# A change to a kernel

A Trainium2 kernel in raw Bass. Each change is traced through the code before it is run; then its result is given, and at the end why.

## The inputs

From the reference program:

~~~python
kernel_name = 'mk_xattn_ffn_d1_seqx_r8_e2d1ea'
~~~

The reference program's inputs, by name, type and shape:

~~~text
x: float32 [4, 256, 128]
ctx_768: float32 [4, 1601, 96]
L0_xattn_Wq: float32 [128, 512]
L0_xattn_Wk: float32 [96, 512]
L0_xattn_Wv: float32 [96, 512]
L0_xattn_Wo: float32 [512, 128]
L0_xattn_bo: float32 [128]
L0_ffn_router_w: float32 [128, 8]
L0_ffn_router_b: float32 [8]
L0_ffn_sw1: float32 [128, 256]
L0_ffn_sb1: float32 [256]
L0_ffn_sw2: float32 [256, 128]
L0_ffn_sb2: float32 [128]
L0_ffn_rw1: float32 [8, 128, 256]
L0_ffn_rb1: float32 [8, 256]
L0_ffn_rw2: float32 [8, 256, 128]
L0_ffn_rb2: float32 [8, 128]
~~~

## The kernel

This version passes the check below. Parts that the changes do not touch are left out, as marked.

~~~python
from contextlib import ExitStack
import concourse.bass as bass
from concourse import mybir
P = 128
WARM = 13
REST_0 = 8
REST_1 = 7
REST_2 = 6
TOP = 2
RING = 4
SCORE_BANKS = 3
LAG = 2
LEAD = 2.5
SLOTS = 7
ALU = mybir.AluOpType
ACT = mybir.ActivationFunctionType
F32 = mybir.dt.float32
F32R = mybir.dt.float32r
AX = mybir.AxisListType
LN_EPS = 1e-5
def key_units(chunks):
    return [list(range(c, min(c + 2, chunks))) for c in range(0, chunks, 2)]
PE_US = {"scores": 0.7, "v": 0.7, "values": 0.43, "max": 0.19, "g": 0.71, "shift": 0.44, "sums": 0.43, "y": 1.75,
         "yt": 0.22, "xt": 0.22, "xn": 0.5, "router": 1.35, "wrow": 0.44}
DVE_US = {"max": 0.51, "g": 1.45, "shift": 0.72, "y": 0.5, "yt": 1.4, "xt": 0.95,
          "xn": 1.5, "router": 0.5, "rank": 2.6, "wrow": 0.7, "stats": 1.0, "quotient": 1.2, "add": 1.2}
EXP_US, COPY_US, TILING_US, HOP_US, ADDED_US = 0.6, 0.6, 0.2, 0.08, 3.0
def plan(batches, pairs, chunks, heads_per_pair, tiles, blocks, halves, experts):
    units = key_units(chunks)
    n_units = len(units)
    order = [(b, p) for b in range(batches) for p in range(pairs)]
    tasks = [("g", 0, 0)]
    n_v0 = 0
    for n, (b, p) in enumerate(order):
        maxima = [("max", b, p, i, t, k) for i in range(heads_per_pair) for t in range(tiles)
                  for k in range(blocks)]
        put = {}
        if n == 1:
            put.update({3: ("stats", 1), 6: ("stats", 2), 9: ("stats", 3)})
        if n == 2:
            put.update({2: ("normal", 1), 4: ("normal", 2), 6: ("normal", 3), 9: ("xn", 0), 11: ("xn", 1)})
        if n and n + 1 < len(order):
            put[len(maxima) // 2 - 1] = ("g",) + order[n + 1]
        for m, task in enumerate(maxima):
            tasks.append(task)
            if n == 0 and m >= 3 and m % 2:
                tasks.append(("v0", n_v0))
                n_v0 += 1
            if m in put:
                tasks.append(put[m])
        if n == 0:
            tasks.insert(8, ("m", 1))
            rest = [("v0", c) for c in range(n_v0, chunks)]
            tasks += rest[:2] + [("shift", b, p)] + rest[2:-2] + [("g",) + order[1]] + rest[-2:]
            start = len(tasks)
    last_max = {t[1:3]: n + 1 for n, t in enumerate(tasks) if t[0] == "max"}
    shifts = order[1:]
    behind = {(1, 2): [("ring", ("y",))], (3, 2): [("ring", ("yt",))], (5, 2): [("norm",)],
              (2, 3): [("ring", ("xt",))], (3, 3): [("ring", ("router",)), ("exp",)],
              (4, 3): [("rank",), ("best",)], (3, 6): [("ring", ("wrow",))]}
    main, held = [], []
    for n, (b, p) in enumerate(order):
        for u, unit in enumerate(units):
            for j, c in enumerate(unit):
                if p == 0 and b:
                    main.append(("ring", ("v", b, c)))
                main.append(("scores", (b, p, u, j)))
                if n and (u, j) in (((4, 0), (4, 1)) if n == 1 else ((0, 1), (1, 1))):
                    main.append(("quotient", order[n - 1] + ((u, j) in ((4, 1), (1, 1)),)))
            if (n, u) == (1, 3):
                main.append(("sums", order[0]))
            if p == 1 and b + 1 < batches and 0 < u <= blocks:
                main.append(("ctx", (b + 1, u - 1)))
            held += [("values", (b, p, u, j)) for j in range(len(unit))]
            if (b, p) == order[-2]:
                main += [("w2", e) for e in range(experts) if e * n_units // experts == u]
            for ago in (2, 3, 6):
                if n < ago:
                    continue
                qb, qp = order[n - ago]
                half = (qb + 1) * halves // batches - 1
                for x in behind.get((u, ago), []):
                    name = x[1][0] if x[0] == "ring" else x[0]
                    if qp == pairs - 1 and name in ("y", "yt", "xt"):
                        main.append(("ring", (name, qb)))
                    elif qp == pairs - 1 and name == "norm":
                        main.append((name, qb))
                    elif qp == pairs - 1 and (qb + 1) % (batches // halves) == 0:
                        main.append(("ring", (name, half)) if x[0] == "ring" else (name, half))
        main += held + [("sums", (b, p))] * (0 < n < len(order) - 1)
        held = []
    def event(task):
        return task if task[0] in ("v0", "stats", "normal", "m") else ("ring", task)
    out, done = [event(t) for t in tasks[:start]], start
    pe = dve = act = 0.0
    free, exp_end, max_end, shift_end, g_end = [0.0] * RING, {}, {}, {}, {}
    n_exp = 0
    index = {w: n for n, w in enumerate(order)}
    split = {0}
    def ready(task):
        return max_end.get(task[1:3], 0.0) if task[0] == "shift" else 0.0
    def put(x):
        nonlocal pe, dve, act
        out.append(x)
        name, w = x[1][0] if x[0] == "ring" else x[0], x[1]
        if x[0] == "ring":
            pe = max(pe, free[-RING], ready(w)) + PE_US[name]
            if name == "v":
                act = max(act, pe + HOP_US) + COPY_US
                free.append(act + HOP_US)
                return
        if name == "sums" and x[0] != "ring":
            pe += PE_US[name]
            return
        if name in DVE_US:
            dve = max(dve, pe + HOP_US) + DVE_US[name] if x[0] == "ring" else dve + DVE_US[name]
        if x[0] == "ring":
            free.append(dve + HOP_US)
        if name == "g":
            g_end[w[1:3]] = dve - DVE_US["g"] / 2 + HOP_US
        if name == "max":
            max_end[w[1:3]] = dve + 0.3
        if name == "shift":
            shift_end[w[1:3]] = dve + HOP_US
    last, apart = None, 0
    v_at = [i for i, x in enumerate(main) if x[0] == "ring" and x[1][0] == "v"] + [len(main) + 9]
    for i, x in enumerate(main):
        kind, w = x
        if v_at[0] <= i:
            v_at.pop(0)
            apart = 0
        if kind == "scores" or kind == "values" and last != "values":
            need = last_max[w[:2]] if kind == "scores" else 0
            n = index[w[0], w[1]] + (w[2] + 1) / n_units + LEAD
            while done < len(tasks) or shifts:
                if shifts and last_max[shifts[0]] <= done:
                    task = ("shift",) + shifts[0]
                    must = kind == "scores" and w[:2] == shifts[0] or last_max[shifts[0]] + 8 <= done
                    if must or max(max_end[shifts[0]], free[-RING]) <= pe and not (v_at[0] - i < 8 and apart):
                        put(("ring", task))
                        apart += 1
                        shifts.pop(0)
                        continue
                if done == len(tasks):
                    break
                task = tasks[done]
                pair = task[1] * pairs + task[2] if len(task) > 2 else 0
                at = free[-RING] if event(task)[0] == "ring" else pe
                if task[0] == "max":
                    at = max(at, g_end.get(task[1:3], 0.0))
                if done >= need and (at > pe or pair > n or task[0] == "max" and task[1] not in split):
                    break
                if done >= need and v_at[0] - i < 8 and apart and event(task)[0] == "ring":
                    break
                apart += event(task)[0] == "ring"
                put(event(task))
                done += 1
        if kind == "scores":
            pe = max(pe, shift_end.get((w[0], w[1]), 0.0), exp_end.get(n_exp - SCORE_BANKS, 0.0)) + PE_US["scores"]
            act = max(act, pe + HOP_US) + EXP_US
            exp_end[n_exp] = act + HOP_US
            n_exp += 1
            out.append(x)
        elif kind == "values":
            if last != "values":
                pe += TILING_US
                dve = max(dve, pe + ADDED_US) + DVE_US["add"]
            pe += PE_US["values"]
            out.append(x)
        else:
            put(x)
            if kind == "ctx" and w[1] == blocks - 1:
                split.add(w[0])
        last = kind
    return out
def expert_order(half, experts):
    return [experts] + list(range(experts)) if half == 0 else list(range(experts)) + [experts]
def plan_experts(experts, chunks, halves, last_pair):
# ... lines 179 to 186 left out
    for h in range(halves):
        for turn, e in enumerate(expert_order(h, experts)):
# ... lines 189 to 196 left out
            weighted = new
            waiting.append(new)
            if len(waiting) > LAG:
                out += [("second", (i, part)) for i in waiting.pop(0) for part in parts[i // per]]
            if h and turn == LAG - 1:
                out.append(("out", (h - 1, None)))
# ... lines 203 to 213 left out
def build(nc, x, ctxT, WqkT, Wv, Wo, bo, router_w, router_b, sw1, sb1, sw2, sb2, rw1, rb1, rw2, rb2, out):
    B, S, D = x.shape
    C, L = ctxT.shape[1:]
    INNER = Wv.shape[1]
    E, _, H = rw1.shape
    DH = 64
    HEADS = INNER // DH
    PAIRS = HEADS // 2
    T = S // P
    NT = B * T
    FULL = L // P
    REST = L - FULL * P
    CH = FULL + 1
    UNITS = key_units(CH)
    NU = len(UNITS)
    ROWC = C
    BLOCKS = 4
    BW = -(-L // BLOCKS)
    BW += BW % 2
    SCALE = float(DH) ** -0.5
    NE = E + 1
    HK = H // P
    HALF = 512
    NHALF = B * S // HALF
    TH = HALF // P
    WLO = 32
# ... lines 240 to 244 left out
    sorts.append([w for w in ring_list if w[0] not in ("v", "back", "spread")])
    nth = {w: k for some in sorts for k, w in enumerate(some)}
    O_BANK = 7
# ... lines 248 to 250 left out
    for n, (kind, w) in enumerate(steps):
# ... lines 252 to 259 left out
    def quarter(i):
        return slice(i * BW, min((i + 1) * BW, L))
    def unit_no(b, p, u):
        return (b * PAIRS + p) * NU + u
    with ExitStack() as ctx:
        def sb(name, shape, dt=F32):
            return ctx.enter_context(nc.sbuf_tensor(name, shape, dt))
        def sem(name):
            return ctx.enter_context(nc.semaphore(name))
# ... lines 269 to 275 left out
        rstd = sb("rstd", [P, NT])
        shift = sb("shift", [P, NT])
        neg_half = sb("neg_half", [P, NT])
        xnT_hi = sb("xnT_hi", [P, B * S], F32R)
# ... lines 280 to 284 left out
        ctxT_hi, ctxT_lo = ctxT_hi_all[0:C + 1], ctxT_lo_all[0:C]
        v_sb = sb("v_sb", [P, CH, INNER])
        g_hi_all = sb("g_hi", [P, 2, HEADS, S], F32R)
        g_lo_all = sb("g_lo", [P, 2, HEADS, S], F32R)
        g_hi, g_lo = g_hi_all[0:C + 1], g_lo_all[0:C]
        early = sb("early", [P, NT * P])
        wqk_sb = early[:, 0:PAIRS * (P + C)]
        by_pair = wqk_sb.rearrange("p (c d) -> p c d", c=PAIRS)
        wqT, wkT = by_pair[:, :, 0:P], by_pair[:, :, P:P + C]
        wv_hi = sb("wv_hi", [C, INNER], F32R)
        wv_lo = sb("wv_lo", [C, INNER], F32R)
        m_all = sb("m", [D, 2, HEADS, C], F32R)
        m_hi, m_lo = m_all[:, 0], m_all[:, 1]
        wo_sb = sb("wo_sb", [P, PAIRS, D])
        maxes = sb("maxes", [P, 2, 2 * T, BLOCKS])
        neg_max = sb("neg_max", [P, 2, 2 * T, C + 1])
        probs = sb("probs", [P, SLOTS, 2, 2 * S])
        wv_sb = probs[0:C, SLOTS - 1, 0, :]
        work = sb("work", [P, 2, 2 * PAIRS * S])
        psum_keys = work[:, 0, :].rearrange("p (a b c) -> p a b c", a=2, b=2)
        ones = sb("ones", [P, DH])
        rden = sb("rden", [P, S])
        oT = work[:, 1, :].rearrange("p (a b c) -> p a b c", a=2, b=PAIRS)
        yT = sb("yT", [P, S])
        bias_rows = sb("bias_rows", [NE * HK + 1, P])
        biasT = sb("biasT", [P, NE * HK + 1])
        w1_sb = work[:].rearrange("p a b -> p (a b)")[:, 0:NE * H].rearrange("p (e h) -> p e h", e=NE)
        w1_hi = sb("w1_hi", [D, NE, H], F32R)
        w1_lo = sb("w1_lo", [D, NE, H], F32R)
        w2_hi = sb("w2_hi", [P, NE, HK, D], F32R)
        w2_sb = raw[:].rearrange("p (e k d) -> p e k d", e=NE, k=HK)
        rw_sb = sb("rw_sb", [D, E])
        rw_hi = sb("rw_hi", [D, E], F32R)
# ... lines 318 to 336 left out
        HID = (B * PAIRS * NU - NU) % SLOTS
        hid = probs[:, HID:HID + 2].rearrange("p a b c -> p (a b) c")
        HIDW = (HID + 2) % SLOTS
# ... lines 340 to 342 left out
        SPLITS = hid_hi.shape[1]
        def w2_lo(e):
            per = L // (HK * D)
            t = (ctxT_hi_all, ctxT_lo_all)[e // per]
            return t[:, B % 2, e % per * HK * D:(e % per + 1) * HK * D].rearrange("p (k d) -> p k d", k=HK)
        ps = ctx.enter_context(nc.psum_tensor("ps", [P, 8, 512], F32))
        def chunk_no(b, p, u, j):
            return (b * PAIRS + p) * CH + UNITS[u][j]
        def s_bank(n):
            return ps[:, n % SCORE_BANKS, :]
        def ring(k):
            return ps[:, ring_banks[k], :]
        o_bank = ps[:, O_BANK, 0:S]
        sums_bank = ps[:, O_BANK, S:2 * S]
        HB = 3
        def out_bank(h, part):
            return ps[:, 3, :] if part is None else ps[:, (O_BANK, 3)[part], 0:S]
        def tokens(h, part):
            return slice(h * HALF, (h + 1) * HALF) if part is None else slice(h * HALF + part * S, h * HALF + part * S + S)
        ctx_hi_ready, ctx_lo_ready = sem("ctx_hi_ready"), sem("ctx_lo_ready")
        wv_hi_ready, w2_hi_ready = sem("wv_hi_ready"), sem("w2_hi_ready")
        g_hi_ready, rden_ready, ranked = sem("g_hi_ready"), sem("rden_ready"), sem("ranked")
        wrow_zero = sem("wrow_zero")
        v_taken = sem("v_taken")
        s_ctx0, s_wqk1 = [sem(f"loaded_ctx0_{i}") for i in range(BLOCKS)], sem("loaded_wqk1")
        s_wqk, s_x0, s_x, s_wv = sem("loaded_wqk"), sem("loaded_x0"), sem("loaded_x"), sem("loaded_wv")
        s_ctx = [sem(f"loaded_ctx{b}") for b in range(B)]
        s_wo, s_bias, s_w1, s_w2 = sem("loaded_wo"), sem("loaded_bias"), sem("loaded_w1"), sem("loaded_w2")
        s_rw, s_b2 = sem("loaded_router"), sem("loaded_b2")
        pool_done = sem("pool_done")
        consts_ready = sem("consts_ready")
        w_split = sem("w_split")
        rstd_ready = sem("rstd_ready")
        var_ready = sem("var_ready")
        dve_done = sem("dve_done")
        setup_filled = sem("setup_filled")
        setup_taken = sem("setup_taken")
        xn0_ready, xn_ready = sem("xn0_ready"), sem("xn_ready")
        s_bias_turned = sem("bias_turned")
        ring_filled = sem("ring_filled")
        ring_taken = sem("ring_taken")
        sums_filled, sums_taken = sem("sums_filled"), sem("sums_taken")
        max_ready = sem("max_ready")
        scores_ready = sem("scores_ready")
        probs_ready = sem("probs_ready")
        values_done = sem("values_done")
# ... lines 389 to 398 left out
        def sums_done(b, p):
            return sums_taken, 2 * (b * PAIRS + p) + 2
        def taken(w):
            if w[0] == "v":
                return v_taken, nth[w] + 1
            if w[0] == "back":
                return out_ready, nth[w] + 1
            if w[0] == "spread":
                return hidw_ready, weighed[items.index((w[1], w[2], HK - 1))]
            return ring_taken, nth[w] + 1
        def activations(n):
            return hid[:, n % 4, :] if items[n][1] == E else hid_w[:, n % 8, :]
        def m_parts(i):
            bank, n = ((0, 1), (2, PAIRS - 1))[i]
            hi, lo = (m.rearrange("p (a two) c -> p two a c", two=2)[:, :, i:i + n, :] for m in (m_hi, m_lo))
            return hi, lo, ps[:, bank:bank + 2, 0:n * C].rearrange("p two (a c) -> p two a c", a=n)
        block = ctx.enter_context(nc.Block())
        items = [(h, e, k) for h in range(NHALF) for e in expert_order(h, E) for k in range(HK)]
        NI = len(items)
        LAST_LO = NI - 2 * HK
# ... lines 419 to 422 left out
        LAST_UNIT = B * PAIRS * NU
        LAST_PAIR = (B - 1, PAIRS - 1)
        HID_UNITS = LAST_UNIT - NU + 2
        HID_SUMS = (B * PAIRS - 1) * (NU - 1) + HID_UNITS - (LAST_UNIT - NU) - 1
        assert HID + 2 <= SLOTS and HIDW + 4 <= SLOTS and (HID_UNITS - 1) % SLOTS == HID + 1
        def adds(pair, u):
            if pair == 0:
                return "pool"
            return "dve" if u == NU - 1 or pair >= B * PAIRS - 2 or pair == B * PAIRS - 3 and u >= 4 else "pool"
        def add_probabilities(ops, engine, then_own, w):
# ... lines 433 to 435 left out
            if u == 0:
                return
            engine.wait_ge(summed, pair * (NU - 1) + u - 1)
            engine.wait_ge(probs_ready, chunk_no(b, p, u, -1) + 1)
            pr = probs[:, n % SLOTS]
            if u == 1:
                if pair >= 2:
                    engine.wait_ge(sums_filled, pair - 1)
                ops.tensor_tensor(acc, probs[:, (n - 1) % SLOTS], pr, ALU.add).then_inc(summed, 1)
            elif u < NU - 1:
# ... lines 446 to 450 left out
        def _(sp):
            xv = x_sb[:].rearrange("p (b j) d -> p b (j d)", j=T)
            xd = x.rearrange("b (p j) d -> p b (j d)", j=T)
            def load_ctx(b):
                if b:
                    sp.wait_ge(ctx_lo_ready, BLOCKS * b)
                for i in range(1 if b else BLOCKS):
                    cs = slice(0, L) if b else quarter(i)
                    sp.dma_start(ctx_raw[:, cs], ctxT[b][:, cs]).then_inc(s_ctx[b] if b else s_ctx0[i], 16)
            sp.dma_start(xv[:, 0:1], xd[:, 0:1]).then_inc(s_x0, 16)
            sp.dma_start(early[:, 0:P + C], WqkT[:, 0:P + C]).then_inc(s_wqk, 16)
            load_ctx(0)
            sp.dma_start(wv_sb, Wv).then_inc(s_wv, 16)
            sp.dma_start(early[:, P + C:PAIRS * (P + C)], WqkT[:, P + C:PAIRS * (P + C)]).then_inc(s_wqk1, 16)
            sp.dma_start(xv[:, 1:B], xd[:, 1:B]).then_inc(s_x, 16)
            sp.dma_start(w1_sb[:, 0:E], rw1.rearrange("e d h -> d e h")).then_inc(s_w1, 16)
            sp.dma_start(w1_sb[:, E], sw1).then_inc(s_w1, 16)
            sp.dma_start(rw_sb[:], router_w).then_inc(s_rw, 16)
            sp.dma_start(rb_sb[:], router_b.rearrange("(o e) -> o e", o=1).to_broadcast([P, E])).then_inc(s_rw, 16)
            sp.dma_start(bias_rows[0:E * HK], rb1.rearrange("e (k p) -> (e k) p", p=P)).then_inc(s_bias, 16)
            sp.dma_start(bias_rows[E * HK:NE * HK], sb1.rearrange("(k p) -> k p", p=P)).then_inc(s_bias, 16)
            sp.dma_start(bias_rows[NE * HK:NE * HK + 1], bo.rearrange("(k p) -> k p", p=P)).then_inc(s_bias, 16)
            sp.dma_start(wo_sb[:], Wo.rearrange("(c p) d -> p c d", p=P)).then_inc(s_wo, 16)
            load_ctx(1)
            sp.wait_ge(pool_done, 4)
            sp.dma_start(b2_rows[0:E], rb2).then_inc(s_b2, 16)
            sp.dma_start(b2_rows[WLO:WLO + E], rb2).then_inc(s_b2, 16)
            sp.dma_start(b2_rows[E:E + 1], sb2.rearrange("(o d) -> o d", o=1)).then_inc(s_b2, 16)
            for b in range(2, B):
                load_ctx(b)
            sp.wait_ge(ctx_lo_ready, BLOCKS * B)
            sp.dma_start(w2_sb[:, 0:E], rw2.rearrange("e (k p) d -> p e k d", p=P)).then_inc(s_w2, 16)
            sp.dma_start(w2_sb[:, E], sw2.rearrange("(k p) d -> p k d", p=P)).then_inc(s_w2, 16)
            n = 0
            for kind, w in steps:
                if kind == "ring" and w[0] == "back":
                    n += 1
                    sp.wait_ge(out_ready, n)
                    t = tokens(*w[1:])
                    b0, b1 = t.start // S, t.stop // S
                    sp.dma_start(out[b0:b1].rearrange("b (p j) d -> p b (j d)", j=T),
                                 out_sb[:, b0 * T:b1 * T, :].rearrange("p (b j) d -> p b (j d)", j=T)
                                 ).then_inc(s_out, 16)
            sp.wait_ge(s_out, 16 * n)
        @block.gpsimd
        def _(pool):
            g = nc.gpsimd
            done = [0]
            def own(ins):
                done[0] += 1
                ins.then_inc(pool_done, 1)
            def then_own(ins):
                own(ins)
                pool.wait_ge(pool_done, done[0])
            def inverse_roots(tiles, round_no):
                pool.wait_ge(var_ready, round_no)
                if round_no == 1:
                    g.tensor_tensor(rstd[:, tiles], veps[:, tiles], neg_half[:, tiles], ALU.pow).then_inc(rstd_ready, 1)
                    return
                then_own(g.tensor_scalar(veps[:, tiles], mv[:, tiles, 1], LN_EPS, None, ALU.add))
                then_own(g.tensor_tensor(rstd[:, tiles], veps[:, tiles], neg_half[:, tiles], ALU.pow))
                then_own(g.tensor_tensor(shift[:, tiles], mv[:, tiles, 0], rstd[:, tiles], ALU.mult))
                g.tensor_scalar(shift[:, tiles], shift[:, tiles], -1.0, None, ALU.mult).then_inc(rstd_ready, 1)
            own(g.memset(ones[:], 1.0))
            own(g.memset(neg_half[:], -0.5))
# ... lines 516 to 521 left out
            def low_part(b, i):
                pool.wait_ge(ctx_hi_ready, BLOCKS * b + i + 1)
                cs = quarter(i)
                g.tensor_tensor(ctxT_lo[:, b % 2, cs], ctx_raw[:, cs], ctxT_hi[0:C, b % 2, cs].bitcast(F32),
                                ALU.subtract).then_inc(ctx_lo_ready, 1)
            low_part(0, 0)
            pool.wait_ge(s_wv, 16)
# ... lines 529 to 582 left out
        def _(act):
            def high_part(b, i):
                act.wait_ge(s_ctx[b] if b else s_ctx0[i], 16)
                if b >= 2:
                    act.wait_ge(scores_ready, chunk_no(b - 1, 0, 0, 0))
                cs = quarter(i)
                nc.scalar.copy(ctxT_hi[0:C, b % 2, cs], ctx_raw[:, cs]).then_inc(ctx_hi_ready, 1)
            def normal(src, tiles, round_no):
                act.wait_ge(rstd_ready, round_no)
                for t in tiles:
                    ins = nc.scalar.activation(xn[:, t, :], src[:, t, :], ACT.Identity, bias=shift[:, t:t + 1],
                                               scale=rstd[:, t:t + 1])
                ins.then_inc(xn_ready, 1)
# ... lines 596 to 605 left out
            for kind, w in steps:
# ... lines 607 to 614 left out
                elif kind == "norm":
                    if w == 0:
                        act.wait_ge(*taken(("xn", 1)))
                    normal(x1, range(w * T, (w + 1) * T), B + w + 1)
                elif kind == "ring" and w[0] == "v":
# ... lines 620 to 624 left out
                elif kind == "w2":
                    if w == 0:
                        act.wait_ge(s_w2, 32)
                        act.wait_ge(scores_ready, chunk_no(B - 1, 0, 0, 0))
                    nc.scalar.copy(w2_hi[:, w], w2_sb[:, w]).then_inc(w2_hi_ready, 1)
                elif kind == "v0":
                    rows = P if w < FULL else REST
                    act.wait_ge(v0_filled, w + 1)
                    nc.scalar.copy(v_sb[0:rows, w, :], ps[0:rows, w % 2, :]).then_inc(v0_taken, 1)
                elif kind == "scores":
                    n, u, j = unit_no(*w[:3]), w[2], w[3]
                    act.wait_ge(scores_ready, chunk_no(*w) + 1)
                    if n == SLOTS - 1:
                        act.wait_ge(w_split, 1)
                    if n >= SLOTS and j == 0:
                        act.wait_ge(values_done, n - SLOTS + 1)
                        pair, uu = (n - SLOTS) // NU, (n - SLOTS) % NU
                        act.wait_ge(summed, pair * (NU - 1) + max(uu, 1))
                    rows = P if UNITS[u][j] < FULL else REST
                    nc.scalar.activation(probs[0:rows, n % SLOTS, j, :], s_bank(chunk_no(*w))[0:rows, :], ACT.Exp,
# ... lines 645 to 654 left out
                elif kind == "split":
                    n = w
                    if n == 0:
                        act.wait_ge(scores_ready, B * PAIRS * CH)
                    if n >= SPLITS:
                        act.wait_ge(w2_done, n - SPLITS + 1)
# ... lines 661 to 681 left out
        def _(dve):
            v = nc.vector
            count = [0]
            def then_own(ins):
                count[0] += 1
                ins.then_inc(dve_done, 1)
                dve.wait_ge(dve_done, count[0])
            def halves(hi, lo, src, signal):
                then_own(v.tensor_copy(hi, src))
                v.tensor_tensor(lo, src, hi.bitcast(F32), ALU.subtract).then_inc(signal, 1)
            def moments(src, tiles):
                for t in tiles:
                    ins = v.bn_stats(stats[:, t, :], src[:, t, :])
                then_own(ins)
                for t in tiles:
                    ins = v.bn_aggr(mv[:, t, :], stats[:, t, :])
                return ins
            def quotient(b, p, i):
                pair, q = b * PAIRS + p, slice(i * P, i * P + P)
                dve.wait_ge(sums_filled, pair + 1)
                v.reciprocal(rden[:, q], sums_bank[:, q]).then_inc(rden_ready, 1)
                dve.wait_ge(rden_ready, 2 * pair + i + 1)
                v.tensor_tensor(oT[:, b % 2, p, q], o_bank[:, q], rden[:, q], ALU.mult).then_inc(sums_taken, 1)
            dve.wait_ge(s_x0, 16)
# ... lines 706 to 718 left out
            for kind, w in steps:
# ... lines 720 to 729 left out
                if kind == "ring" and w[0] != "v":
# ... lines 731 to 741 left out
                    elif w[0] == "g":
                        hs = slice(2 * w[2], 2 * w[2] + 2)
                        gv = src[0:C, :].rearrange("p (h s) -> p h s", h=2)
                        hi = g_hi[0:C, b % 2, hs, :]
                        v.tensor_copy(hi, gv).then_inc(g_hi_ready, 1)
                        dve.wait_ge(g_hi_ready, b * PAIRS + w[2] + 1)
                        v.tensor_tensor(g_lo[:, b % 2, hs, :], gv, hi.bitcast(F32), ALU.subtract
                                        ).then_inc(ring_taken, 1)
                    elif w[0] == "max":
                        _, b, p, i, t, blk = w
                        v.tensor_reduce(maxes[:, p % 2, i * T + t, blk:blk + 1], src[:, 0:BW], AX.X,
                                        ALU.max).then_inc(ring_taken, 1)
                        if (i, t, blk) == (1, T - 1, BLOCKS - 1):
                            dve.wait_ge(*taken(w))
                            v.tensor_reduce(neg_max[:, p % 2, :, C], maxes[:, p % 2, :, :], AX.X, ALU.max,
                                            negate=True).then_inc(max_ready, 1)
                    elif w[0] == "shift":
                        p = w[2]
                        v.tensor_copy(g_hi[C:C + 1, b % 2, 2 * p:2 * p + 2, :],
                                      src[C:C + 1, :].rearrange("p (h s) -> p h s", h=2)).then_inc(ring_taken, 1)
                    elif w[0] == "y":
                        v.tensor_scalar(yT[:], src[:, 0:S], biasT[:, NE * HK:NE * HK + 1], None,
                                        ALU.add).then_inc(ring_taken, 1)
                    elif w[0] == "yt":
                        tiles = range(b * T, (b + 1) * T)
                        v.tensor_tensor(x1[:, b * T:(b + 1) * T, :], src[:, 0:T * D].rearrange("p (t d) -> p t d", t=T),
                                        x_sb[:, b * T:(b + 1) * T, :], ALU.add).then_inc(ring_taken, 1)
                        dve.wait_ge(*taken(w))
                        moments(x1, tiles).then_inc(var_ready, 1)
                    elif w[0] == "xt":
                        halves(xnT_hi[:, b * S:(b + 1) * S], xnT_lo[:, b * S:(b + 1) * S], src[:, 0:S], ring_taken)
                    elif w[0] == "router":
                        if b == 0:
                            dve.wait_ge(s_rw, 32)
                        v.tensor_tensor(logit[:], src[:, 0:TH * E].rearrange("p (t e) -> p t e", e=E),
                                        rb_sb[:].unsqueeze(1).to_broadcast([P, TH, E]), ALU.add).then_inc(ring_taken, 1)
                        dve.wait_ge(*taken(w))
                        ins = v.tensor_reduce(neg_lmax[:], logit[:], AX.X, ALU.max, negate=True)
                        if b < NHALF - 1:
                            ins.then_inc(logit_ready, 1)
                            continue
                        then_own(ins)
                        v.tensor_tensor(logit[:], logit[:], neg_lmax[:].unsqueeze(2).to_broadcast([P, TH, E]), ALU.add
# ... lines 785 to 849 left out
        def _(pe):
            mm, turn = nc.tensor.matmul, nc.tensor.transpose
            idr = ident[:]
            def three(dst, a_hi, a_lo, b_hi, b_lo, start=True, stop=True):
                mm(dst, a_hi, b_hi, start=start, stop=False)
                mm(dst, a_hi, b_lo, start=False, stop=False)
                return mm(dst, a_lo, b_hi, start=False, stop=stop)
            def keep_awake(n):
                for _ in range(n):
                    mm(ps[0:DH, 4, 0:DH], ones[:], ones[:], start=True, stop=True)
            pe.wait_ge(pool_done, 1)
            keep_awake(WARM)
            def product_of_weights(i):
                for p in ((0,), range(1, PAIRS))[i]:
                    for r in range(2):
                        rows, j = slice(DH * r, DH * r + DH), p - i
                        ins = mm(ps[:, 2 * i + r, j * C:(j + 1) * C], wqT[rows, p, :], wkT[rows, p, :],
                                 start=True, stop=True)
                ins.then_inc(setup_filled, 1)
# ... lines 869 to 877 left out
            def ring_free(k):
                if ring_last[k] is not None:
                    pe.wait_ge(*taken(ring_list[ring_last[k]]))
            def row_sums(b, p):
                pair = b * PAIRS + p
                pe.wait_ge(summed, (pair + 1) * (NU - 1))
                for i in range(2):
                    ins = mm(sums_bank[DH * i:DH * (i + 1), :], ones[:, :],
                             psum_keys[:, pair % 2, 0, i * S:(i + 1) * S], start=True, stop=True)
                ins.then_inc(sums_filled, 1)
            for kind, w in steps:
                if kind == "sums":
                    row_sums(*w)
                if kind == "ring":
# ... lines 892 to 905 left out
                    elif w[0] == "g":
                        if b == 0:
                            pe.wait_ge(setup_taken, 3 if w[2] else 2)
                        if b and w[2] == 0:
                            pe.wait_ge(*taken(("xn", 1)))
                        for i in range(2):
                            h = 2 * w[2] + i
                            q = slice(b * S, (b + 1) * S)
                            ins = three(dst[0:C, i * S:(i + 1) * S], m_hi[:, h, :], m_lo[:, h, :],
                                        xnT_hi[:, q], xnT_lo[:, q])
                    elif w[0] == "v":
                        c = w[2]
                        rows = P if c < FULL else REST
                        pe.wait_ge(ctx_lo_ready, BLOCKS * (b + 1))
                        ks = slice(c * P, c * P + rows)
                        ins = three(dst[0:rows, :], ctxT_hi[0:C, b % 2, ks], ctxT_lo[:, b % 2, ks], wv_hi[:], wv_lo[:])
                    elif w[0] == "max":
                        _, b, p, i, t, blk = w
                        k0 = min(blk * BW, L - BW)
                        pe.wait_ge(g_hi_ready, b * PAIRS + p + 1)
                        pe.wait_ge(ctx_hi_ready, BLOCKS * b + blk + 1)
                        ins = mm(dst[:, 0:BW], g_hi[0:C, b % 2, 2 * p + i, t * P:(t + 1) * P],
                                 ctxT_hi[0:C, b % 2, k0:k0 + BW], start=True, stop=True)
                    elif w[0] == "shift":
                        p = w[2]
                        pe.wait_ge(max_ready, b * PAIRS + p + 1)
                        for j in range(2 * T):
                            ins = turn(dst[0:C + 1, j * P:(j + 1) * P], neg_max[:, p % 2, j, :], idr)
                    elif w[0] == "y":
                        pe.wait_ge(*sums_done(b, PAIRS - 1))
                        pe.wait_ge(s_wo, 16)
                        for c in range(PAIRS):
                            ins = mm(dst[:, 0:S], wo_sb[:, c, :], oT[:, b % 2, c, :], start=(c == 0),
                                     stop=(c == PAIRS - 1))
                    elif w[0] == "yt":
                        pe.wait_ge(*taken(("y", b)))
                        for t in range(T):
                            ins = turn(dst[:, t * D:(t + 1) * D], yT[:, t * P:(t + 1) * P], idr)
                    elif w[0] == "xt":
                        pe.wait_ge(xn_ready, B + b)
                        for t in range(T):
                            ins = turn(dst[:, t * P:(t + 1) * P], xn[:, b * T + t, :], idr)
                    elif w[0] == "router":
                        pe.wait_ge(w_split, 3)
                        pe.wait_ge(*taken(("xt", (b + 1) * B // NHALF - 1)))
                        for t in range(TH):
                            q = slice((b * TH + t) * P, (b * TH + t + 1) * P)
                            ins = three(dst[:, t * E:(t + 1) * E], xnT_hi[:, q], xnT_lo[:, q], rw_hi[:], rw_lo[:])
                    elif w[0] == "wrow":
                        pe.wait_ge(w_ready, b + 1)
                        for t in range(TH):
                            ins = turn(dst[:, t * P:(t + 1) * P], wrow[:, b * TH + t, :], idr)
                    elif w[0] == "back":
                        h, part = w[1:]
                        pe.wait_ge(outT_taken, h + 1 + (part or 0))
                        q = tokens(h, part)
                        for t in range(q.start // P, q.stop // P):
                            ins = turn(dst[:, t * P - q.start:(t + 1) * P - q.start], outT[:, t * P:(t + 1) * P], idr)
                    elif w[0] == "spread":
                        h, e = w[1:]
                        pe.wait_ge(*taken(("wrow", h)))
                        ins = mm(dst, select[:, e:e + 1].to_broadcast([P, P]), wT[:, h * HALF:(h + 1) * HALF],
                                 start=True, stop=True)
                    ins.then_inc(ring_filled, 1)
                    if w == ("g", 0, 0):
                        for _ in range(REST_2):
                            mm(ps[0:DH, 7, 0:DH], ones[:], ones[:], start=True, stop=True)
                elif kind == "m":
                    pe.wait_ge(s_wqk1, 16)
                    product_of_weights(1)
                elif kind == "scores":
                    b, p, u, j = w
                    n, c = chunk_no(*w), UNITS[u][j]
                    if n == 0:
                        pe.wait_ge(consts_ready, 3)
                        pe.wait_ge(v0_taken, CH)
                        pe.wait_ge(setup_taken, 3)
                    if j == 0:
                        if u == 0 and p == 0:
                            pe.wait_ge(ctx_lo_ready, BLOCKS * (b + 1))
                        pe.wait_ge(*taken(("shift", b, p)))
                    if n >= SCORE_BANKS:
                        pe.wait_ge(probs_ready, n - SCORE_BANKS + 1)
                    rows = P if c < FULL else REST
                    ks = slice(c * P, c * P + rows)
                    dst = s_bank(n)[0:rows, :]
                    gh = g_hi[:, b % 2, 2 * p:2 * p + 2, :].rearrange("p h s -> p (h s)")
                    gl = g_lo[:, b % 2, 2 * p:2 * p + 2, :].rearrange("p h s -> p (h s)")
                    mm(dst, ctxT_hi[:, b % 2, ks], gh, start=True, stop=False)
                    mm(dst, ctxT_hi[0:C, b % 2, ks], gl, start=False, stop=False)
                    ins = mm(dst, ctxT_lo[:, b % 2, ks], gh[0:C], start=False, stop=True)
                    ins.then_inc(scores_ready, 1)
                elif kind == "values":
                    b, p, u, j = w
                    n, pair, c = unit_no(b, p, u), b * PAIRS + p, UNITS[u][j]
                    if j == 0:
                        pe.wait_ge(probs_ready, chunk_no(b, p, u, -1) + 1)
                        if u == 0 and pair:
                            pe.wait_ge(*sums_done(*divmod(pair - 1, PAIRS)))
                    rows = P if c < FULL else REST
                    if p == 0 and b:
                        pe.wait_ge(*taken(("v", b, c)))
                    for i in range(2):
                        h = 2 * p + i
                        ins = mm(o_bank[DH * i:DH * (i + 1), :], v_sb[0:rows, c, h * DH:(h + 1) * DH],
                                 probs[0:rows, n % SLOTS, j, i * S:(i + 1) * S], start=(c == 0), stop=(c == CH - 1))
                    if c == UNITS[u][-1]:
                        ins.then_inc(values_done, 1)
                elif kind == "v0":
                    c = w
                    rows = P if c < FULL else REST
                    pe.wait_ge(ctx_lo_ready, (c * P + rows - 1) // BW + 1)
                    if c == 0:
                        pe.wait_ge(w_split, 1)
# ... lines 1020 to 1025 left out
                elif kind == "first":
                    n, (h, e, k) = w, items[w]
                    if n == 0:
                        pe.wait_ge(probs_ready, B * PAIRS * CH)
                        pe.wait_ge(w_split, 3)
                    if n >= HB:
                        pe.wait_ge(hid_ready, n - HB + 1)
                    pe.wait_ge(*taken(("xt", (h + 1) * B // NHALF - 1)))
                    q = slice(h * HALF, (h + 1) * HALF)
                    ks = slice(k * P, (k + 1) * P)
                    three(ps[:, n % HB, :], w1_hi[:, e, ks], w1_lo[:, e, ks], xnT_hi[:, q], xnT_lo[:, q]
                          ).then_inc(h_ready, 1)
                elif kind == "second":
# ... lines 1039 to 1042 left out
                    if n % per == 0:
                        pe.wait_ge(*sums_done(*LAST_PAIR))
                        pe.wait_ge(s_b2, 48)
                        pe.wait_ge(w2_split, NE)
                        pe.wait_ge(*taken(ring_list[LAST_OF_3]))
                        if h:
                            pe.wait_ge(outT_taken, h)
                        pe.wait_ge(*taken(("wrow", h)))
                        mm(acc, b2_rows[:], wT[:, q].bitcast(F32), start=True, stop=False)
                    pe.wait_ge(hid_lo_ready, n + 1)
# ... lines 1053 to 1059 left out
_INS = ["x", "ctx_T", "WqkT", "L0_xattn_Wv", "L0_xattn_Wo", "L0_xattn_bo",
        "L0_ffn_router_w", "L0_ffn_router_b", "L0_ffn_sw1", "L0_ffn_sb1", "L0_ffn_sw2", "L0_ffn_sb2",
        "L0_ffn_rw1", "L0_ffn_rb1", "L0_ffn_rw2", "L0_ffn_rb2"]
def kernel(**inputs):
# ... lines 1064 to 1074 left out
    for name in _INS:
        a = _np.ascontiguousarray(given[name])
        arrays[f"in_{name}_dram"] = a
        args.append(nc.dram_tensor(f"in_{name}_dram", a.shape, _mybir.dt.from_np(a.dtype), kind="ExternalInput").ap())
    shape = inputs["x"].shape
    out = nc.dram_tensor("out_0_dram", shape, _mybir.dt.from_np(_np.dtype("float32")), kind="ExternalOutput").ap()
# ... lines 1081 to 1084 left out
~~~

## The check

Each version is built for the chip and then run in the instruction-level simulator with its race detector on. The run must end, and the outputs must be finite and agree with the reference within bounds. A version can fail by a data race, a semaphore race, a deadlock, NaN or inf, wrong values, a read of memory that it has not written, or a refusal by the build. The simulator fills memory that was never written with NaN and refuses most reads of bytes that still belong to an earlier tile.

## Change 1, to the kernel above

~~~diff
--- before.py
+++ after.py
@@ -24,7 +24,7 @@
          "yt": 0.22, "xt": 0.22, "xn": 0.5, "router": 1.35, "wrow": 0.44}
 DVE_US = {"max": 0.51, "g": 1.45, "shift": 0.72, "y": 0.5, "yt": 1.4, "xt": 0.95,
           "xn": 1.5, "router": 0.5, "rank": 2.6, "wrow": 0.7, "stats": 1.0, "quotient": 1.2, "add": 1.2}
-EXP_US, COPY_US, TILING_US, HOP_US, ADDED_US = 0.6, 0.6, 0.2, 0.08, 3.0
+EXP_US, COPY_US, TILING_US, HOP_US, ADDED_US, SHIFT_US = 0.6, 0.6, 0.2, 0.08, 3.0, 3.5
 def plan(batches, pairs, chunks, heads_per_pair, tiles, blocks, halves, experts):
     units = key_units(chunks)
     n_units = len(units)
@@ -54,7 +54,6 @@
             tasks += rest[:2] + [("shift", b, p)] + rest[2:-2] + [("g",) + order[1]] + rest[-2:]
             start = len(tasks)
     last_max = {t[1:3]: n + 1 for n, t in enumerate(tasks) if t[0] == "max"}
-    shifts = order[1:]
     behind = {(1, 2): [("ring", ("y",))], (3, 2): [("ring", ("yt",))], (5, 2): [("norm",)],
               (2, 3): [("ring", ("xt",))], (3, 3): [("ring", ("router",)), ("exp",)],
               (4, 3): [("rank",), ("best",)], (3, 6): [("ring", ("wrow",))]}
@@ -97,14 +96,12 @@
     n_exp = 0
     index = {w: n for n, w in enumerate(order)}
     split = {0}
-    def ready(task):
-        return max_end.get(task[1:3], 0.0) if task[0] == "shift" else 0.0
     def put(x):
         nonlocal pe, dve, act
         out.append(x)
         name, w = x[1][0] if x[0] == "ring" else x[0], x[1]
         if x[0] == "ring":
-            pe = max(pe, free[-RING], ready(w)) + PE_US[name]
+            pe = max(pe, free[-RING]) + PE_US[name]
             if name == "v":
                 act = max(act, pe + HOP_US) + COPY_US
                 free.append(act + HOP_US)
@@ -120,8 +117,6 @@
             g_end[w[1:3]] = dve - DVE_US["g"] / 2 + HOP_US
         if name == "max":
             max_end[w[1:3]] = dve + 0.3
-        if name == "shift":
-            shift_end[w[1:3]] = dve + HOP_US
     last, apart = None, 0
     v_at = [i for i, x in enumerate(main) if x[0] == "ring" and x[1][0] == "v"] + [len(main) + 9]
     for i, x in enumerate(main):
@@ -132,17 +127,7 @@
         if kind == "scores" or kind == "values" and last != "values":
             need = last_max[w[:2]] if kind == "scores" else 0
             n = index[w[0], w[1]] + (w[2] + 1) / n_units + LEAD
-            while done < len(tasks) or shifts:
-                if shifts and last_max[shifts[0]] <= done:
-                    task = ("shift",) + shifts[0]
-                    must = kind == "scores" and w[:2] == shifts[0] or last_max[shifts[0]] + 8 <= done
-                    if must or max(max_end[shifts[0]], free[-RING]) <= pe and not (v_at[0] - i < 8 and apart):
-                        put(("ring", task))
-                        apart += 1
-                        shifts.pop(0)
-                        continue
-                if done == len(tasks):
-                    break
+            while done < len(tasks):
                 task = tasks[done]
                 pair = task[1] * pairs + task[2] if len(task) > 2 else 0
                 at = free[-RING] if event(task)[0] == "ring" else pe
@@ -155,6 +140,9 @@
                 apart += event(task)[0] == "ring"
                 put(event(task))
                 done += 1
+                if done == last_max.get(task[1:3]):
+                    out.append(("shift", task[1:3]))
+                    shift_end[task[1:3]] = max_end[task[1:3]] + SHIFT_US
         if kind == "scores":
             pe = max(pe, shift_end.get((w[0], w[1]), 0.0), exp_end.get(n_exp - SCORE_BANKS, 0.0)) + PE_US["scores"]
             act = max(act, pe + HOP_US) + EXP_US
@@ -297,7 +285,8 @@
         m_hi, m_lo = m_all[:, 0], m_all[:, 1]
         wo_sb = sb("wo_sb", [P, PAIRS, D])
         maxes = sb("maxes", [P, 2, 2 * T, BLOCKS])
-        neg_max = sb("neg_max", [P, 2, 2 * T, C + 1])
+        neg_max = sb("neg_max", [P, 2 * T, C + 1])
+        neg_row = sb("neg_row", [P, 2, 2 * T], F32R)
         probs = sb("probs", [P, SLOTS, 2, 2 * S])
         wv_sb = probs[0:C, SLOTS - 1, 0, :]
         work = sb("work", [P, 2, 2 * PAIRS * S])
@@ -368,6 +357,7 @@
         s_wqk, s_x0, s_x, s_wv = sem("loaded_wqk"), sem("loaded_x0"), sem("loaded_x"), sem("loaded_wv")
         s_ctx = [sem(f"loaded_ctx{b}") for b in range(B)]
         s_wo, s_bias, s_w1, s_w2 = sem("loaded_wo"), sem("loaded_bias"), sem("loaded_w1"), sem("loaded_w2")
+        s_shift = [sem(f"shifted_{pair}") for pair in range(1, B * PAIRS)]
         s_rw, s_b2 = sem("loaded_router"), sem("loaded_b2")
         pool_done = sem("pool_done")
         consts_ready = sem("consts_ready")
@@ -476,13 +466,25 @@
             sp.dma_start(b2_rows[0:E], rb2).then_inc(s_b2, 16)
             sp.dma_start(b2_rows[WLO:WLO + E], rb2).then_inc(s_b2, 16)
             sp.dma_start(b2_rows[E:E + 1], sb2.rearrange("(o d) -> o d", o=1)).then_inc(s_b2, 16)
-            for b in range(2, B):
-                load_ctx(b)
-            sp.wait_ge(ctx_lo_ready, BLOCKS * B)
-            sp.dma_start(w2_sb[:, 0:E], rw2.rearrange("e (k p) d -> p e k d", p=P)).then_inc(s_w2, 16)
-            sp.dma_start(w2_sb[:, E], sw2.rearrange("(k p) d -> p k d", p=P)).then_inc(s_w2, 16)
             n = 0
             for kind, w in steps:
+                if kind == "shift":
+                    b, p = w
+                    sp.wait_ge(max_ready, b * PAIRS + p + 1)
+                    if b >= 2:
+                        sp.wait_ge(scores_ready, chunk_no(b - 2, p, 0, 0) + CH)
+                    row = g_hi[C:C + 1, b % 2, 2 * p:2 * p + 2, :].bitcast(F32)
+                    for i in range(2):
+                        for t in range(T):
+                            j = i * T + t
+                            sp.dma_start(row[:, i, t * P:(t + 1) * P], neg_row[:, p % 2, j:j + 1].bitcast(F32),
+                                         allow_slow_non_contiguous=True).then_inc(s_shift[b * PAIRS + p - 1], 16)
+                if kind == "scores" and w[1:] == (2, 0, 0) and w[0] + 2 < B:
+                    load_ctx(w[0] + 2)
+                if kind == "scores" and w == (B - 2, 2, 0, 0):
+                    sp.wait_ge(ctx_lo_ready, BLOCKS * B)
+                    sp.dma_start(w2_sb[:, 0:E], rw2.rearrange("e (k p) d -> p e k d", p=P)).then_inc(s_w2, 16)
+                    sp.dma_start(w2_sb[:, E], sw2.rearrange("(k p) d -> p k d", p=P)).then_inc(s_w2, 16)
                 if kind == "ring" and w[0] == "back":
                     n += 1
                     sp.wait_ge(out_ready, n)
@@ -753,8 +755,11 @@
                                         ALU.max).then_inc(ring_taken, 1)
                         if (i, t, blk) == (1, T - 1, BLOCKS - 1):
                             dve.wait_ge(*taken(w))
-                            v.tensor_reduce(neg_max[:, p % 2, :, C], maxes[:, p % 2, :, :], AX.X, ALU.max,
-                                            negate=True).then_inc(max_ready, 1)
+                            pair = b * PAIRS + p
+                            if pair >= 3:
+                                dve.wait_ge(s_shift[pair - 3], 64)
+                            v.tensor_reduce(neg_row[:, p % 2, :] if pair else neg_max[:, :, C], maxes[:, p % 2, :, :],
+                                            AX.X, ALU.max, negate=True).then_inc(max_ready, 1)
                     elif w[0] == "shift":
                         p = w[2]
                         v.tensor_copy(g_hi[C:C + 1, b % 2, 2 * p:2 * p + 2, :],
@@ -930,7 +935,7 @@
                         p = w[2]
                         pe.wait_ge(max_ready, b * PAIRS + p + 1)
                         for j in range(2 * T):
-                            ins = turn(dst[0:C + 1, j * P:(j + 1) * P], neg_max[:, p % 2, j, :], idr)
+                            ins = turn(dst[0:C + 1, j * P:(j + 1) * P], neg_max[:, j, :], idr)
                     elif w[0] == "y":
                         pe.wait_ge(*sums_done(b, PAIRS - 1))
                         pe.wait_ge(s_wo, 16)
@@ -983,7 +988,10 @@
                     if j == 0:
                         if u == 0 and p == 0:
                             pe.wait_ge(ctx_lo_ready, BLOCKS * (b + 1))
-                        pe.wait_ge(*taken(("shift", b, p)))
+                        if b or p:
+                            pe.wait_ge(s_shift[b * PAIRS + p - 1], 64)
+                        else:
+                            pe.wait_ge(*taken(("shift", b, p)))
                     if n >= SCORE_BANKS:
                         pe.wait_ge(probs_ready, n - SCORE_BANKS + 1)
                     rows = P if c < FULL else REST
~~~

### Trace

1. The diff, in order.
- `SHIFT_US = 3.5` is a planner constant.
- `shifts` and `ready` go, and `put` no longer sets `shift_end`.
- The planner loop becomes `while done < len(tasks)` and appends `("shift", (b, p))` after a pair's last max.
- `neg_max` becomes `[P, 2*T, C+1]`. `neg_row [P, 2, 2*T]` F32R is new, as is one `s_shift` semaphore for each pair from 1.
- SP issues four DMAs per pair from `neg_row` columns into row C of `g_hi`. `load_ctx(2..)` and the w2 loads move into its step loop.
- DVE writes `neg_row` (`neg_max` for pair 0) after a wait on `s_shift[pair-3]`.
- The PE transpose reads `neg_max[:, j, :]`, and scores wait on `s_shift` except for pair 0.

2. Sizes. `stats` and `normal` tasks 1 to 3 match B = 4. T = 2 gives S = 256, and INNER = 512 (`v_sb` is filled from a whole 512-column bank) gives PAIRS = 4. There are 16 pairs and 15 new semaphores, against the 256 on the core, of which some are reserved. The printed declarations are below the remainder. Halving `neg_max` outweighs the 32 bytes of `neg_row`.

3. Does every pair get its shift step exactly once, before its scores? Each pair has 2·2·4 = 16 maxima. From pair 1 on, inserted tasks follow index 11 at the latest, so the last max is the pair's last task. After `done += 1`, `done == last_max.get(task[1:3])` holds only there. `("xn", 0)[1:3]` is `(0,)` and matches no key, and a `g` comes earlier. Pair 0 lies in `tasks[:start]` and keeps its ring shift. For pair 1, scores (0,1,0,0) has `need = last_max[(0,1)]`, and neither break fires while `done < need`. The same holds for pair 15. `max_end` is set by the preceding `put`, so the lookup cannot fail.

4. Does any engine mishandle the new kind? PE tests `sums`, `ring`, `m`, `scores` and so on; DVE's printed branch tests `ring`; ACT's printed branches name their kinds. The pool loop and the ring bookkeeping are left out, and nothing is assumed of them.

5. The DMA source. DVE reduces `[P,4,4]` to `[P,4]` in `neg_row[:, p % 2, :]`, then increments `max_ready`. SP waits `max_ready >= b*PAIRS+p+1`: pair 1 waits for 2, pair 15 for 16. One engine makes the increments, one per pair, so the awaited value belongs to that pair's write.

6. Is a `neg_row` slot reused too early? PAIRS is even, so p % 2 equals pair % 2. Pair 3 reuses pair 1's slot and waits `s_shift[0] >= 64`, which is pair 1's semaphore. Pair 9 waits `s_shift[6]`, pair 7's; pair 15 waits `s_shift[12]`, pair 13's. Pair 2 takes slot 0, where pair 0 wrote nothing because it used `neg_max`. Four DMAs of 16 make exactly 64, so partial counts cannot meet the wait. The Trainium skill's DMA page says only the full count means all data landed, and warns of sharing a semaphore among transfers; waiting for the total of all four avoids that case.

7. The destination. Row C at `b % 2`, heads 2p and 2p+1, was last read by scores of (b-2, p). SP waits `scores_ready >= chunk_no(b-2, p, 0, 0) + CH`. For (2,0) that is CH, all of pair 0's chunks; for (3,3) it is 8·CH, through pair 7. The increment sits on the last of three matmuls, and matmuls finish in program order. Pair 0's DVE write of row C precedes those scores through `taken(("shift", 0, 0))`. DVE's `g` writes and the max matmuls touch only `0:C`, so they do not meet row C.

8. The dropped ring wait also covered `g_lo`. Can scores now read `g_lo` before its subtraction lands? Its completion increments `ring_taken`. Before reducing into `neg_row`, DVE executes `dve.wait_ge(*taken(w))` for the pair's last max, later than `g` in the same DVE count. So `max_ready` implies `g_lo` landed, SP waits for `max_ready`, and PE waits for SP's DMAs. The chain goes through completion semaphores, so both parts of g are covered for pairs 1, 8 and 15 alike.

9. The moved context loads. `load_ctx(2)` sits at scores (0,2,0,0) and waits `ctx_lo_ready >= 8`. The ctx steps for batch 1 stand at units 1 to 4 of (0,1), earlier in the list, and their data comes from `load_ctx(1)` before the loop. `load_ctx(3)` waits for 12 at (1,2,0,0), after batch 2's ctx steps. Each low part follows its high part by `ctx_hi_ready`, so both readers of `ctx_raw` are finished. The w2 load at (2,2,0,0) waits for 16, after batch 3's ctx steps at (2,1); its ACT copies stand at (3,2) and wait `s_w2 >= 32`.

10. Can SP's new order close a cycle? A shift waits for its own maxima, just before it in the list, and for scores about five pairs earlier. DVE's wait for pair 3 needs the shift of pair 1, also earlier. SP holds no load needed by an earlier step: batch 2's maxima need `load_ctx(2)`, which precedes batch 2's ctx steps. With every printed wait pointing backward, no cycle appears.

11. Operand rules. The destination is `[1, 128]` and the source `[128, 1]`, 128 four-byte elements each, with partitions from dim 0 on both sides. The Trainium skill does not say that the two shapes must match. Both sides are `bitcast(F32)`, so there is no casting DMA, which the skill's DMA page gives to GpSimd only. `allow_slow_non_contiguous=True` is passed, and the runs are one element long. One such DMA has about 128 short descriptors, far below 65,535.

12. Does an F32R matmul see unrounded bits? The reduce writes an F32R tile, so rounding happens there and the DMA copies those bits; before, the `tensor_copy` into `g_hi` rounded. The max operation sums nothing, and the output is four bytes wide. A builder check that demanded an F32R producer for row C could object to the F32 view. The Trainium skill does not state one, so this remains a small doubt.

13. The transpose for pair 0 reads `neg_max[:, j, :]`, `[P, C+1]`. DVE fills column C of all four rows. The fill of the other columns is in left-out lines; a whole-tensor fill would suit the new shape. Later pairs no longer read `neg_max`, so one slot suffices.

14. No printed line yields a fault. The riskiest new access is the DMA into row C of `g_hi`. It is closed by the `scores_ready` wait before it and the `s_shift >= 64` wait after it. The leftover risk is a build refusal over the F32 view or the DMA shapes. The forecast is a pass.

Verdict before the run: it passes the check (chance of passing: 77 in 100).

### Result

The version passed the check. It also gave the right result on a Trainium2 chip.

## Why change 1 passed

A near version deadlocked:

~~~text
DeadlockException: Deadlock detected!
simulate(): machine quiescent with 46 timeline(s) still parked — deadlock:
  core 0 I-1798: parked on SemWait { wait: SyncWait { sync_type: semaphore, id: 154, ant_name: Some("ring_filled"), wait_mode: sem_ge_imm, wait_value: Some(28), wait_reg: None }, receive_overhead_ns: 7 }
  core 0 I-242: parked on SemWait { wait: SyncWait { sync_type: semaphore, id: 160, ant_name: Some("probs_ready"), wait_mode: sem_ge_imm, wait_value: Some(4), wait_reg: None }, receive_overhead_ns: 35 }
[cut]
~~~

From that version to this one:

~~~diff
--- before.py
+++ after.py
@@ -989,5 +989,5 @@
                         if u == 0 and p == 0:
                             pe.wait_ge(ctx_lo_ready, BLOCKS * (b + 1))
-                        if n:
+                        if b or p:
                             pe.wait_ge(s_shift[b * PAIRS + p - 1], 64)
                         else:
~~~

Scores of pair 0 must never index `s_shift`. The list is built for `range(1, B * PAIRS)`, so pair 0 has no entry, and `b * PAIRS + p - 1` is -1 there. Python reads -1 as the last entry, pair 15's semaphore. The line `if b or p:` sends every unit of pair 0 to `taken(("shift", 0, 0))` instead.

The near version tested `n`, where `n = chunk_no(*w)`. That is 0 only for pair 0's first chunk; at unit 1, j = 0, it is 2. The PE then waited for 64 on the last pair's semaphore, while that shift needs maxima the PE issues much later. The message fits: an instruction is parked on `probs_ready` 4, the value `chunk_no(0, 0, 1, -1) + 1`, so unit 1's exponentials never finished. Likely this is the probability adder, and the wait on `ring_filled` 28 is DVE waiting for the PE. The PE's own entry is not in the uncut lines.

For pairs 1 to 15 the data order holds: `max_ready` before SP's four DMAs, a separate semaphore per pair, and `64` as their full total. The Trainium skill's DMA page says only the full count shows landed data. The index rule comes from the code and Python.

The trace in hindsight. The forecast was right. Steps 5 to 8 decided it: source written before SP reads, slot reuse held by `s_shift[pair - 3]`, row C freed by `scores_ready`, and `g_lo` covered through `max_ready`.

The trace never tested the index -1 that `if b or p:` keeps away from pair 0; step 1 only noted that pair 0 is excepted, and step 10 spoke of waits generally.

Step 12's doubt about the F32 view and step 11's about unequal DMA shapes are settled: the build accepted both, and the chip result was right. Step 13 rested on left-out lines for the fill of `neg_max`, and step 4 left the pool loop and ring bookkeeping open.

To carry over. When per-item semaphores replace a shared counter and the first item has none, evaluate the index and its guard at every unit of that first item, since -1 silently selects the last semaphore. Check that the guard tests the pair, not a chunk counter that is already nonzero inside the first pair.
